# A change to a kernel

A Trainium2 kernel in Tile for eight cores. Each change is traced through the code before it is run; then its result is given, and at the end why.

## The kernel

This version passes the check below. Parts that the changes do not touch are left out, as marked.

~~~python
import numpy as np
import concourse.bass as bass
import concourse.tile as tile
from concourse import mybir
from concourse.libnrt import (
    TRN2_NUM_CORES_PER_NODE,
    PhysicalAddress,
    get_dma_mask_from_physical,
    logical_to_physical_core_id,
)
BF = mybir.dt.bfloat16
F32 = mybir.dt.float32
ACTF = mybir.ActivationFunctionType
ALU = mybir.AluOpType
AX = mybir.AxisListType
ENG = mybir.EngineType
NODE = TRN2_NUM_CORES_PER_NODE
EPS = 1e-5
MAGIC = 12582912.0
GROUPS = [list(range(8))]
def input_shard_spec():
    return {}
def _phys_of(node_parity):
    return [logical_to_physical_core_id(lg, node_parity, trn_type="TRN2") for lg in range(NODE)]
def _bits(mask):
    return [e for e in range(16) if mask >> e & 1]
def _tables():
# ... lines 28 to 33 left out
    mask[0] = np.concatenate([np.tile(own, (1, 2)), np.tile(strict, (1, 2))], axis=0)
    mask[1] = np.concatenate([np.tile(own, (1, 2)), np.tile(own, (1, 2))], axis=0)
# ... lines 36 to 39 left out
    fr = np.tile(fr, (16, 1))
# ... lines 41 to 43 left out
    for p in range(128):
        qsel[p, (p // 8) % 4] = 1.0
    bsel = np.repeat(np.eye(4, dtype=np.float32)[:, :, None], 128, axis=2).astype(bf)
    return bsel, mask.astype(bf), cs.astype(bf), qsel.astype(bf)
LAT = {
    ("PE", "DVE"): 200, ("PE", "ACT"): 200, ("PE", "POOL"): 200, ("DVE", "PE"): 178, ("ACT", "PE"): 176, ("POOL", "PE"): 170,
    ("ACT", "DVE"): 155, ("DVE", "ACT"): 170, ("DVE", "DVE"): 127, ("POOL", "DVE"): 75, ("DVE", "POOL"): 155,
    ("POOL", "POOL"): 100, ("PE", "PE"): 0, ("ACT", "ACT"): 0, ("POOL", "ACT"): 100, ("ACT", "POOL"): 155,
}
class Op:
    def __init__(self, eng, dur, fn, deps, acq, rel, ready, bias):
        self.eng, self.dur, self.fn, self.acq, self.rel, self.ready, self.bias = eng, dur, fn, acq, rel, ready, bias
        self.deps = [d if isinstance(d, tuple) else (d, None) for d in deps if d is not None]
        self.users = []
        self.rank = None
class Hold:
    def __init__(self, kind):
        self.kind, self.slot, self.left = kind, None, 0
class Planner:
    def __init__(self, slots):
        self.ops = []
        self.slots = {k: list(range(n)) for k, n in slots.items()}
    def op(self, eng, dur, fn, *deps, acq=None, rel=None, ready=0, bias=0):
        o = Op(eng, dur, fn, deps, acq, rel, ready, bias)
        if rel is not None:
            rel.left += 1
        for d, _ in o.deps:
            d.users.append(o)
        self.ops.append(o)
        return o
    def lat(self, d, o, extra):
        return LAT[(d.eng, o.eng)] if extra is None else extra
    def run(self):
        for o in reversed(self.ops):
            best = 0
            for u in o.users:
                for d, e in u.deps:
                    if d is o:
                        best = max(best, u.rank + self.lat(o, u, e))
            o.rank = best + o.dur + o.bias
        free = {}
        waiting = {}
        for o in self.ops:
            waiting.setdefault(o.eng, []).append(o)
            free[o.eng] = 0
        for o in self.ops:
            o.end = None
        t, left = 0, len(self.ops)
        releases = []
        while left:
            progressed = False
            nxt = []
            for r in list(releases):
                if r[0] <= t:
                    r[1].left -= 1
                    if r[1].left == 0:
                        self.slots[r[1].kind].append(r[1].slot)
                        self.slots[r[1].kind].sort()
                    releases.remove(r)
                else:
                    nxt.append(r[0])
            for eng, lst in waiting.items():
                if free[eng] > t:
                    nxt.append(free[eng])
                    continue
                cand = []
                for o in lst:
                    if any(d.end is None for d, _ in o.deps):
                        continue
                    rt = max([o.ready] + [d.end + self.lat(d, o, e) for d, e in o.deps])
                    if rt > t:
                        nxt.append(rt)
                        continue
                    if o.acq is not None and not self.slots[o.acq.kind]:
                        continue
                    cand.append(o)
                if cand:
                    o = max(cand, key=lambda c: c.rank)
                    lst.remove(o)
                    if o.acq is not None:
                        o.acq.slot = self.slots[o.acq.kind].pop(0)
                    o.fn()
                    o.start, o.end = t, t + o.dur
                    free[eng] = o.end
                    if o.rel is not None:
                        releases.append((o.end + 180, o.rel))
                        nxt.append(o.end + 180)
                    nxt.append(o.end)
                    left -= 1
                    progressed = True
            if not progressed:
                t = min(n for n in nxt if n > t)
def kernel(tc: tile.TileContext, ins: dict, outs: list) -> None:
# ... lines 137 to 143 left out
    ins = {k: v[tuple(slice(None) for _ in v.shape)] for k, v in ins.items()}
    pools = []
    def pool(**kw):
        g = tc.tile_pool(**kw)
        pools.append(g)
        return g.__enter__()
    K = pool(name="konst", bufs=1)
    W = pool(name="work", bufs=4)
    PP = pool(name="probs", bufs=6)
    PS = pool(name="psum", bufs=1, space=bass.MemoryType.PSUM)
    s_tiles = [PS.tile([128, 2, 512], F32, tag=f"S{i}", name=f"S{i}") for i in range(3)]
    acc_t = PS.tile([128, 512], F32, tag="acc", name="acc")
    mt_t = PS.tile([128, 512], F32, tag="mt", name="mt")
    V, A, G, T = nc.vector, nc.scalar, nc.gpsimd, nc.tensor
    def as_bf(ap):
        return ap.bitcast(BF)
    def acopy(dst, src):
        A.activation(dst, src, ACTF.Copy)
    def mm(o, l, r, start=True, stop=True, skip=False):
        T.matmul(o, lhsT=l, rhs=r, start=start, stop=stop, skip_group_check=skip)
    pid_s = nc.sync.partition_id()
    par_s, bat_s = pid_s % 2, pid_s // 2
    pid_a = nc.scalar.partition_id()
    par_a, bat_a = pid_a % 2, pid_a // 2
    x = ins["L0_attn_x"]
    xk = K.tile([128, 8, 128], BF, name="xk")
    xv = x.rearrange("b (kb r two) d -> b two r kb d", two=2, r=64)
    ident = K.tile([128, 128], BF, name="ident")
    wq = K.tile([128, 1024], BF, name="wq")
    wku = K.tile([32, 128], BF, name="wku")
    wvu = K.tile([32, 128], BF, name="wvu")
    wkd = K.tile([128, 64], BF, name="wkd")
    wvd = K.tile([128, 64], BF, name="wvd")
    xres = K.tile([128, 4, 128], BF, name="xres")
    wo = K.tile([128, 8, 128], BF, name="wo")
    rhs = K.tile([128, 128], BF, name="rhs")
    wkqv = K.tile([128, 3, 128], BF, name="wkqv")
    wo1 = K.tile([128, 128], BF, name="wo1")
    w1 = K.tile([128, 4, 128], BF, name="w1")
    w2 = K.tile([128, 512], BF, name="w2")
    b1r = K.tile([4, 128], BF, name="b1r")
    bsel = K.tile([4, 4, 128], BF, name="bsel")
    b2 = K.tile([1, 128], BF, name="b2")
    maskt = K.tile([128, 128], BF, name="maskt")
    csT = K.tile([128, 2, 2, 4, 128], BF, name="csT")
    qself = K.tile([128, 4], BF, name="qself")
    A.dma_start(out=wq[:], in_=ins["L0_attn_wq"][:, :])
    nc.sync.dma_start(out=xk[0:64, 0:2], in_=xv[bass.ds(bat_s, 1), bass.ds(par_s, 1), :, 0:2, :])
    A.dma_start(out=xk[64:128, 0:2], in_=xv[bass.ds(bat_a, 1), bass.ds(1 - par_a, 1), :, 0:2, :])
    nc.sync.dma_start(out=xk[0:64, 2:8], in_=xv[bass.ds(bat_s, 1), bass.ds(par_s, 1), :, 2:8, :])
    A.dma_start(out=xk[64:128, 2:8], in_=xv[bass.ds(bat_a, 1), bass.ds(1 - par_a, 1), :, 2:8, :])
    G.memset(ident[:], 1.0)
    G.affine_select(
        out=ident[:], in_=ident[:], pattern=[[1, 128]], compare_op=ALU.is_equal, fill=0.0, base=0, channel_multiplier=-1
    )
    G.dma_start(out=wku[:], in_=ins["L0_attn_wk_up"][:, :])
    G.dma_start(out=wkd[:], in_=ins["L0_attn_wk_down"][:, :])
    G.dma_start(out=wvd[:], in_=ins["L0_attn_wv_down"][:, :])
    nc.sync.dma_start(out=maskt[:], in_=t_mask[bass.ds(par_s, 1), :, :])
    nc.sync.dma_start(out=wvu[:], in_=ins["L0_attn_wv_up"][:, :])
    nc.sync.dma_start(out=rhs[:], in_=ins["L0_ffn_rhs"][:, :])
    nc.sync.dma_start(out=wo[:], in_=ins["L0_attn_wo"].rearrange("(h k) d -> k h d", h=8))
    xrv = x.rearrange("b (c r two) d -> b two r c d", two=2, r=128)
    nc.sync.dma_start(out=xres[:], in_=xrv[bass.ds(bat_s, 1), bass.ds(par_s, 1), :, :, :])
    nc.sync.dma_start(out=wkqv[:], in_=ins["L1_attn_W_KQV"].rearrange("(k e) d -> e k d", k=3))
    nc.sync.dma_start(out=wo1[:], in_=ins["L1_attn_W_O"][:, :])
    nc.sync.dma_start(out=qself[:], in_=t_qsel[:, :])
    for half, dyn in ((0, par_s), (1, 1 - par_s)):
        nc.sync.dma_start(out=csT[:, half], in_=t_cs[bass.ds(dyn, 1), :, :, :, :])
    nc.sync.dma_start(out=w1[:], in_=ins["L1_ffn_W1"].rearrange("(b f) e -> f b e", b=4))
    nc.sync.dma_start(out=w2[:], in_=ins["L1_ffn_W2"][:, :])
    nc.sync.dma_start(out=b1r[:], in_=ins["L1_ffn_b1"].rearrange("(b f) -> b f", b=4))
    nc.sync.dma_start(out=b2[:], in_=ins["L1_ffn_b2"].unsqueeze(0))
    nc.sync.dma_start(out=bsel[:], in_=t_bsel[:, :, :])
    pd = [K.tile([128, 2, 2, 256], BF, name=f"pd{i}") for i in range(4)]
    v0 = K.tile([128, 8, 2, 33], BF, name="v0")
    v1 = K.tile([128, 8, 16, 9], BF, name="v1")
    neghalf = K.tile([128, 1], F32, name="neghalf")
    ones_f = K.tile([128, 128], F32, name="ones_f")
    ones_b = K.tile([1, 128], BF, name="ones_b")
    x2T = K.tile([128, 4, 2, 128], BF, name="x2T")
    every = K.tile([128, 4, 8, 128], BF, name="every")
    for t in pd:
        G.memset(t[:, :, :, 0:64], 0.0)
    G.memset(v0[:, :, :, 32:33], 1.0)
    G.memset(neghalf[:], -0.5)
    G.memset(ones_f[:], 1.0)
    G.memset(ones_b[:], 1.0)
    G.memset(v1[:, :, :, 8:9], 1.0)
    G.memset(every[:], 0.0)
    P = Planner({"S": 3, "mt": 1})
    op = P.op
    def S(h):
        return s_tiles[h.slot]
    xT = K.tile([128, 8, 2, 64], BF, name="xT")
    wkuT = K.tile([128, 32], BF, name="wkuT")
    wqT = K.tile([128, 8, 128], BF, name="wqT")
    wqk = K.tile([128, 4, 2, 2, 32], BF, name="wqk")
    wkd4 = K.tile([128, 2, 2, 32], BF, name="wkd4")
    for dup in range(2):
        op("POOL", 150, lambda dup=dup: G.tensor_copy(wkd4[:, :, dup, :], wkd[:].rearrange("p (g l) -> p g l", g=2)), ready=4300)
    wkd_op = P.ops[-1]
    hq = Hold("S")
    def f():
        for h in range(8):
            T.transpose(as_bf(S(hq)[:, h // 4, 128 * (h % 4) // 2 : 128 * (h % 4) // 2 + 64]), wq[:, h * 128 : (h + 1) * 128], ident[:])
    o_wqT = op("PE", 856, f, acq=hq, ready=3200)
    hk = Hold("mt")
    o_kuT = op("PE", 107, lambda: T.transpose(as_bf(mt_t[:, 0:16]), wku[:], ident[0:32, 0:32]), acq=hk, ready=3300)
    c_kuT = op("DVE", 85, lambda: V.tensor_copy(wkuT[:], as_bf(mt_t[:, 0:16])), o_kuT, rel=hk)
    c_wq0 = op("DVE", 331, lambda: V.tensor_copy(wqT[:, 0:4].rearrange("p a b -> p (a b)"), as_bf(S(hq)[:, 0, 0:256])), o_wqT, rel=hq)
    c_wq1 = op("ACT", 478, lambda: acopy(wqT[:, 4:8].rearrange("p a b -> p (a b)"), as_bf(S(hq)[:, 1, 0:256])), o_wqT, rel=hq)
    hx0 = Hold("S")
    def f():
        for i in range(2):
            T.transpose(as_bf(S(hx0)[:, 0, 64 * i : 64 * i + 64]), xk[:, i, :], ident[:])
    o_x0 = op("PE", 214, f, acq=hx0, ready=3800)
    c_x0 = op("DVE", 198, lambda: V.tensor_copy(xT[:, 0:2].rearrange("p a h r -> p (a h r)"), as_bf(S(hx0)[:, 0, 0:128])), o_x0, rel=hx0)
    hqk = Hold("S")
    def f():
        for h in range(8):
            mm(S(hqk)[:, 0, 32 * h : 32 * h + 32], wqT[:, h, :], wkuT[:])
    o_qk = op("PE", 216, f, c_wq0, c_wq1, c_kuT, acq=hqk)
    def qk_src():
        return S(hqk)[:, 0, 0:256].rearrange("p (g j l) -> p j g l", g=2, l=32)
    c_qk0 = op("DVE", 331, lambda: V.tensor_copy(wqk[:, :, :, 0, :], qk_src()), o_qk, rel=hqk)
    c_qk1 = op("ACT", 264, lambda: acopy(wqk[:, :, :, 1, :], qk_src()), o_qk, rel=hqk)
    hx1 = Hold("S")
    def f():
        for i in range(6):
            T.transpose(as_bf(S(hx1)[:, 0, 64 * i : 64 * i + 64]), xk[:, 2 + i, :], ident[:])
    o_x1 = op("PE", 642, f, acq=hx1, ready=4700)
    c_x1 = [
        op("ACT", 372, lambda: acopy(xT[:, 2:5].rearrange("p a h r -> p (a h r)"), as_bf(S(hx1)[:, 0, 0:192])), o_x1, rel=hx1),
        op("DVE", 460, lambda: V.tensor_copy(xT[:, 5:8].rearrange("p a h r -> p (a h r)"), as_bf(S(hx1)[:, 0, 192:384])), o_x1, rel=hx1),
    ]
    k0 = K.tile([128, 1024], BF, name="k0")
    q0 = K.tile([128, 4, 4, 128], BF, name="q0")
    K0, Q0, V0 = [None] * 4, [None] * 4, [None] * 4
    def proj0(c):
        xdep = [c_x0] if c == 0 else ([c_x1[0]] if c == 1 else c_x1)
        h1, h2 = Hold("mt" if c == 0 else "S"), Hold("S")
        on_act = c <= 1
        def b1_():
            return mt_t if c == 0 else S(h1)[:, 0, :]
        def f():
            t = b1_()
            mm(t[:, 0:256], wkd4[:].rearrange("p g u l -> p (g u l)"), xT[:, 2 * c : 2 * c + 2].rearrange("p a h r -> p (a h r)"))
            for i in range(2):
                mm(t[:, 256 + 64 * i : 320 + 64 * i], xT[:, 2 * c + i].rearrange("p h r -> p (h r)"), wvd[:])
        o = op("PE", 320, f, *xdep, wkd_op, acq=h1, ready=5100)
        e = "ACT" if on_act else "DVE"
        cp = acopy if on_act else V.tensor_copy
        K0[c] = op(e, 264 if on_act else 331, lambda: cp(k0[:, c * 256 : (c + 1) * 256], b1_()[:, 0:256]), o, rel=h1)
        V0[c] = op(
            e, 158 if on_act else 198,
            lambda: cp(v0[:, 2 * c : 2 * c + 2, :, 0:32], b1_()[:, 256:384].rearrange("p (a g l) -> p a g l", a=2, g=2)),
            o, rel=h1,
        )
        def f():
            for j in range(4):
                mm(
                    S(h2)[:, j // 2, 128 * (j % 2) : 128 * (j % 2) + 128],
                    wqk[:, j].rearrange("p g u l -> p (g u l)"),
                    xT[:, 2 * c : 2 * c + 2, 0, :],
                )
        o = op("PE", 428, f, *xdep, c_qk0, c_qk1, acq=h2)
        def qcp(cp, j2):
            return lambda: cp(q0[:, c, 2 * j2 : 2 * j2 + 2].rearrange("p j r -> p (j r)"), S(h2)[:, j2, 0:256])
        Q0[c] = [
            op("DVE", 331, qcp(V.tensor_copy, 0), o, rel=h2),
            op("ACT", 264, qcp(acopy, 1), o, rel=h2) if on_act else op("DVE", 331, qcp(V.tensor_copy, 1), o, rel=h2),
        ]
    for c in range(4):
        proj0(c)
    wvo = K.tile([128, 2, 128], BF, name="wvo")
    rhsq = K.tile([128, 128], BF, name="rhsq")
    rsc_b = K.tile([128, 128], F32, name="rsc_b")
    wvuT = K.tile([128, 32], BF, name="wvuT")
    rT = K.tile([128, 128], BF, name="rT")
    def vop(dur, fn, *deps, **kw):
        return op("DVE", dur, fn, *deps, **kw)
    def quantize_ops(src, dep, n, wd):
        am = W.tile([128, 1], F32, tag="am" + n, name="am")
        sc = W.tile([128, 1], F32, tag="sc" + n, name="sc")
        ri = W.tile([128, 1], F32, tag="ri" + n, name="ri")
        y = W.tile([128, 128], F32, tag="qy" + n, name="qy")
        q = W.tile([128, 128], BF, tag="qq" + n, name="qq")
        o = vop(202, lambda: V.tensor_reduce(am[:], src, axis=AX.X, op=ALU.max, apply_absolute_value=True), dep)
        o = osc = vop(69, lambda: V.tensor_scalar(sc[:], am[:], 1e-12, 1.0 / 127.0, op0=ALU.max, op1=ALU.mult), o)
        o = vop(75, lambda: V.reciprocal(ri[:], sc[:]), o)
        o = vop(196, lambda: V.tensor_scalar(y[:], src, ri[:, 0:1], MAGIC, op0=ALU.mult, op1=ALU.add), o)
        o = vop(135, lambda: V.tensor_scalar(y[:], y[:], MAGIC + 127.0, MAGIC - 127.0, op0=ALU.min, op1=ALU.max), o)
        o = vop(135, lambda: V.tensor_scalar(q[:], y[:], MAGIC, None, op0=ALU.subtract), o)
        return o, osc, sc, q
    hA = Hold("S")
    def f():
        T.transpose(as_bf(S(hA)[:, 0, 0:16]), wvu[:], ident[0:32, 0:32])
        T.transpose(as_bf(S(hA)[:, 0, 64:128]), rhs[:], ident[:])
    o = op("PE", 134, f, acq=hA, ready=6300)
    c_vu = vop(81, lambda: V.tensor_copy(wvuT[:], as_bf(S(hA)[:, 0, 0:16])), o, rel=hA)
    c_rT = vop(131, lambda: V.tensor_copy(rT[:], as_bf(S(hA)[:, 0, 64:128])), o, rel=hA)
    o_rq, o_rsc, rsc, rq = quantize_ops(rT[:], c_rT, "r", 0)
    dg = K.tile([128, 128], F32, name="dg")
    o_dg = op("POOL", 400, lambda: G.tensor_scalar(dg[:], ident[:], rsc[:, 0:1], None, op0=ALU.mult), o_rsc)
    hB = Hold("S")
    def f():
        for g in range(2):
            for h in range(4):
                mm(S(hB)[32 * h : 32 * h + 32, 0, 128 * g : 128 * g + 128], wvuT[:], wo[:, 4 * g + h, :], skip=True)
    o = op("PE", 323, f, c_vu, acq=hB, ready=7500)
    c_wvo = vop(331, lambda: V.tensor_copy(wvo[:].rearrange("p g d -> p (g d)"), S(hB)[:, 0, 0:256]), o, rel=hB)
    hC = Hold("S")
    def f():
        T.transpose(as_bf(S(hC)[:, 0, 0:64]), rq[:], ident[:])
        mm(S(hC)[:, 0, 128:256], ones_f[:], dg[:])
    o = op("PE", 533, f, o_rq, o_dg, acq=hC)
    c_rq = vop(131, lambda: V.tensor_copy(rhsq[:], as_bf(S(hC)[:, 0, 0:64])), o, rel=hC)
    c_rsc = vop(198, lambda: V.tensor_copy(rsc_b[:], S(hC)[:, 0, 128:256]), o, rel=hC)
    wT1 = K.tile([128, 5, 128], BF, name="wT1")
    wo1T = K.tile([128, 128], BF, name="wo1T")
    hD = Hold("S")
    def f():
        for i in range(4):
            T.transpose(as_bf(S(hD)[:, 0, 64 * i : 64 * i + 64]), wkqv[:, i, :] if i < 3 else wo1[:], ident[:])
    o = op("PE", 428, f, acq=hD, ready=8800)
    c_wT = vop(
        463, lambda: V.tensor_copy(wT1[:, 0:5:2, :], as_bf(S(hD)[:, 0, 0:192]).rearrange("p (a b) -> p a b", b=128)), o, rel=hD
    )
    c_wo1 = vop(131, lambda: V.tensor_copy(wo1T[:], as_bf(S(hD)[:, 0, 192:256])), o, rel=hD)
    c_rot = None
    for i in range(2):
        d2 = wT1[:, 2 * i + 1, :].rearrange("p (a two) -> p a two", two=2)
        s2 = wT1[:, 2 * i, :].rearrange("p (a two) -> p a two", two=2)
        op("POOL", 332, lambda d2=d2, s2=s2: G.tensor_scalar(d2[:, :, 0], s2[:, :, 1], -1.0, None, op0=ALU.mult), c_wT)
        c_rot = op("POOL", 176, lambda d2=d2, s2=s2: G.tensor_copy(d2[:, :, 1], s2[:, :, 0]), c_wT, (c_rot, 0) if c_rot else None)
    w1T = K.tile([128, 4, 128], BF, name="w1T")
    w2T = K.tile([128, 4, 128], BF, name="w2T")
    c_ffw = {}
    def ternary(key, src, dst, rdy):
        n = key
        rs = K.tile([128, 1], F32, name="rs" + n)
        th = K.tile([128, 3], F32, name="th" + n)
        lo = K.tile([128, 512], BF, name="lo" + n)
        hi = K.tile([128, 512], BF, name="hi" + n)
        wt = K.tile([128, 512], BF, name="wt" + n)
        o = vop(602, lambda: V.tensor_reduce(rs[:], src, axis=AX.X, op=ALU.add, apply_absolute_value=True), ready=rdy)
        h = Hold("mt")
        o = op("PE", 60, lambda: mm(mt_t[:, 0:1], ones_f[:], rs[:]), o, acq=h)
        o = vop(69, lambda: V.tensor_scalar(th[:, 0:1], mt_t[:, 0:1], 1.0 / 65536.0, 1e-8, op0=ALU.mult, op1=ALU.max), o, rel=h)
        o1 = vop(69, lambda: V.tensor_scalar(th[:, 1:2], th[:, 0:1], -0.5, None, op0=ALU.mult), o)
        o2 = vop(69, lambda: V.tensor_scalar(th[:, 2:3], th[:, 0:1], 0.5, None, op0=ALU.mult), o)
        o1 = vop(263, lambda: V.tensor_scalar(lo[:], src, th[:, 1:2], None, op0=ALU.is_lt), o1)
        o2 = vop(263, lambda: V.tensor_scalar(hi[:], src, th[:, 2:3], None, op0=ALU.is_gt), o2)
        o = vop(335, lambda: V.tensor_tensor(wt[:], hi[:], lo[:], op=ALU.subtract), o1, o2)
        h = Hold("mt")
        def f():
            for i in range(4):
                T.transpose(as_bf(mt_t[:, 64 * i : 64 * i + 64]), wt[:, i * 128 : (i + 1) * 128], ident[:])
        o = op("PE", 428, f, o, acq=h)
        c_ffw[key] = vop(331, lambda: V.tensor_copy(dst[:].rearrange("p a b -> p (a b)"), as_bf(mt_t[:, 0:256])), o, rel=h)
    ternary("w1", w1[:].rearrange("p a b -> p (a b)"), w1T, 12000)
    ternary("w2", w2[:], w2T, 12000)
    def layernorm_ops(src, dst, dep, n, psum=False, rel=None):
        st = W.tile([128, 6], F32, tag="st" + n, name="st")
        mv = W.tile([128, 2], F32, tag="mv" + n, name="mv")
        rs = W.tile([128, 1], F32, tag="rs" + n, name="rs")
        o = vop(202, lambda: V.bn_stats(st[:], src()), dep)
        o = vop(75, lambda: V.bn_aggr(mv[:], st[:]), o)
        def f():
            G.tensor_scalar(rs[:], mv[:, 1:2], EPS, None, op0=ALU.add)
            G.tensor_tensor(rs[:], rs[:], neghalf[:], op=ALU.pow)
        o = op("POOL", 790, f, o)
        return vop(
            319 if psum else 196,
            lambda: V.tensor_scalar(dst, src(), mv[:, 0:1], rs[:, 0:1], op0=ALU.subtract, op1=ALU.mult),
            o, rel=rel,
        )
    def through_psum(pe_dur, pe_fn, deps, dve_dur, dve_fn, ready=0):
        h = Hold("mt")
        o = op("PE", pe_dur, pe_fn, *deps, acq=h, ready=ready)
        return vop(dve_dur, dve_fn, o, rel=h)
    k1 = K.tile([128, 8, 2, 64], BF, name="k1")
    q1 = K.tile([128, 4, 4, 128], BF, name="q1")
    x2 = [K.tile([128, 128], BF, name=f"x2_{c}") for c in range(4)]
    x3b = [K.tile([128, 128], BF, name=f"x3b_{c}") for c in range(4)]
    x3T = K.tile([128, 4, 128], BF, name="x3T")
    yo = [K.tile([128, 128], BF, name=f"yo{c}") for c in range(4)]
    K1, Q1, V1, X3T = [None] * 4, [None] * 4, [None] * 4, [None] * 4
    same = _phys_of(0) == _phys_of(1)
    n_arms = NODE if same else 4 * NODE
    def arm_target(arm, r):
        ph = _phys_of(arm.node_id_4 & 1)[arm.logical - arm.logical % 8 + r]
        pa = PhysicalAddress.from_phys(ph)
        return pa, get_dma_mask_from_physical(arm.pa.phys, ph)
    def xchg_x2(c):
        for arm in tc.SwitchCoreId([ENG.Pool], n=n_arms):
            pa, mask = arm_target(arm, (arm.logical % 8) ^ 1)
            eng = _bits(mask)[:16]
            cc.remote_dma(
                x2T[:, c, 1, :], x2T[:, c, 0, :], remote_sem=cc.sems[c], pid=pa.pnc, routing_id=pa.rid,
                dma_engine_mask=sum(1 << e for e in eng),
            )
            cc.wait_inc(cc.sems[c], len(eng), acquire=[x2T[:, c, 1, :]])
    def send_out(c):
        for arm in tc.SwitchCoreId([ENG.Pool], n=n_arms):
            rank = arm.logical % 8
            if rank == 0:
                G.tensor_copy(every[:, c, 0, :], yo[c][:])
                cc.wait_inc(cc.sems[4 + c], 7 * 2, acquire=[every[:, c, :, :]])
            else:
                pa, mask = arm_target(arm, 0)
                eng = _bits(mask)
                eng = [eng[(2 * rank) % len(eng)], eng[(2 * rank + 1) % len(eng)]]
                cc.remote_dma(
                    every[:, c, rank, :], yo[c][:], remote_sem=cc.sems[4 + c], pid=pa.pnc, routing_id=pa.rid,
                    dma_engine_mask=sum(1 << e for e in eng),
                )
        ov = out.rearrange("b (c r p) d -> c r b (p d)", c=4, p=2)
        nc.sync.dma_start(out=ov[c], in_=every[:, c].rearrange("q (b p) d -> q b (p d)", p=2))
    def tail0(c, on, dep):
        onf = on[:].rearrange("p h l -> p (h l)")
        oT = W.tile([128, 2, 128], BF, tag="oT", name="oT")
        r1 = W.tile([128, 128], F32, tag="r1", name="r1")
        x1 = W.tile([128, 128], F32, tag="x1", name="x1")
        qT = W.tile([128, 128], BF, tag="qT", name="qT")
        f0 = W.tile([128, 128], F32, tag="f0", name="f0")
        def f():
            for i in range(2):
                T.transpose(as_bf(mt_t[:, 64 * i : 64 * i + 64]), onf[:, i * 128 : (i + 1) * 128], ident[:])
        o = through_psum(214, f, [dep], 198, lambda: V.tensor_copy(oT[:].rearrange("p a b -> p (a b)"), as_bf(mt_t[:, 0:128])))
        def f():
            for i in range(2):
                mm(mt_t[:, 0:128], oT[:, i, :], wvo[:, i, :], start=i == 0, stop=i == 1)
        o = through_psum(214, f, [o, c_wvo], 202, lambda: V.tensor_tensor(r1[:], mt_t[:, 0:128], xres[:, c, :], op=ALU.add))
        ox1 = layernorm_ops(lambda: r1[:], x1[:], o, "a")
        o, _, sc, q = quantize_ops(x1[:], ox1, "l", 0)
# ... lines 481 to 495 left out
        qa = W.tile([128, 128], BF, tag="qa", name="qa")
        qb = W.tile([128, 128], BF, tag="qb", name="qb")
        qs_ = W.tile([128, 128], BF, tag="qs", name="qs")
        h = Hold("mt")
        def f():
            for i in range(2):
                mm(mt_t[:, i * 128 : (i + 1) * 128], wT1[:, 2 + i, :], x2T[:, c, 0, :])
# ... lines 503 to 518 left out
        ta = W.tile([128, 2, 128], BF, tag="ta", name="ta")
        tb = W.tile([128, 2, 128], BF, tag="tb", name="tb")
        hk = Hold("mt")
        def f():
            for i in range(2):
                mm(mt_t[:, i * 256 : (i + 1) * 256], wT1[:, i, :], x2T[:, c].rearrange("p h r -> p (h r)"))
# ... lines 525 to 537 left out
        def f():
            for i in range(2):
                for h_ in range(2):
                    mm(
                        mt_t[64 * h_ : 64 * h_ + 64, i * 128 : (i + 1) * 128],
                        x2T[:, c, h_, 64 * i : 64 * i + 64], wT1[:, 4, :], skip=True,
                    )
# ... lines 545 to 548 left out
    def tail1a(c, on, dep):
        aT = W.tile([128, 128], BF, tag="aT", name="aT")
        r3 = W.tile([128, 128], F32, tag="r3", name="r3")
# ... lines 552 to 560 left out
        X3T[c] = through_psum(
            107, lambda: T.transpose(as_bf(mt_t[:, 0:64]), x3b[c][:], ident[:]), [o],
            131, lambda: V.tensor_copy(x3T[:, c, :], as_bf(mt_t[:, 0:64])),
        )
    def tail1b(c, last_scores, last_exp):
        h = Hold("S")
        g = W.tile([128, 4, 128], BF, tag="g", name="g")
        def f():
            t = S(h)[:, 0, :]
            mm(t, b1r[:], bsel[:].rearrange("p b r -> p (b r)"), skip=True)
            for b in range(4):
                mm(t[:, 128 * b : 128 * b + 128], w1T[:, b, :], x3T[:, c, :], start=False, skip=True)
        o = op("PE", 855, f, X3T[c], c_ffw["w1"], (last_scores, 0), acq=h)
        o = op("ACT", 480 + (1283 if c == 0 else 0), lambda: A.activation(g[:].rearrange("p b r -> p (b r)"), S(h)[:, 0, :], ACTF.Gelu), o, last_exp)
        def f():
            t = S(h)[:, 1, 0:128]
            mm(t, ident[:], x3b[c][:], stop=False)
            mm(t, ones_b[:], b2[:], start=False, stop=False)
            for b in range(4):
                mm(t, g[:, b, :], w2T[:, b, :], start=False, stop=b == 3)
        o = op("PE", 642, f, o, c_ffw["w2"])
        o = layernorm_ops(lambda: S(h)[:, 1, 0:128], yo[c][:], o, "d", psum=True, rel=h)
        op("POOL", 400, lambda: send_out(c), o)
    pd_use, pf_use = [None] * 4, [None] * 6
    counts = {"pd": 0, "pf": 0}
    state = {"sc": None, "exp": None}
    def batch(layer, c, jobs, diag, acc):
        h = Hold("S")
        box = {}
        def f_sc():
            s = S(h)
            if diag:
                for kb, lo, hi, o0, o1 in ((2 * c + 1, 64, 128, 0, 64), (2 * c, 0, 128, 64, 192)):
                    for i, (kT, heads, q, vs) in enumerate(jobs):
                        mm(s[:, i, 0:384].rearrange("p (u w) -> p u w", u=2)[:, :, o0:o1], kT(kb), q[:, :, lo:hi])
            else:
                for i, (kT, heads, q, vs, kb) in enumerate(jobs):
                    mm(s[:, i, :].rearrange("p (u w) -> p u w", u=4), kT(kb), q)
        kdeps = (K0 if layer == 0 else K1)[: c + 1]
        qdeps = (Q0 if layer == 0 else Q1)[c]
        vdeps = (V0 if layer == 0 else V1)[: c + 1]
        o_sc = op("PE", 520, f_sc, *kdeps, *qdeps, (state["sc"], 0) if state["sc"] else None, acq=h)
        state["sc"] = o_sc
        scale = 128.0**-0.5 if layer == 0 else 8.0**-0.5
        if diag:
            n = counts["pd"]
            counts["pd"] += 1
            p = pd[n % 4]
            prev = pd_use[n % 4]
            def f_exp():
                A.activation(p[:, :, :, 64:256], S(h)[:, :, 0:384].rearrange("p i (u w) -> p i u w", u=2), ACTF.Exp, scale=scale)
# ... lines 612 to 614 left out
        else:
            n = counts["pf"]
            counts["pf"] += 1
            p = PP.tile([128, 2, 4, 128], BF, tag="pf", name="pf")
            prev = pf_use[n % 6]
            def f_exp():
                A.activation(p[:].rearrange("p i u w -> p i (u w)"), S(h)[:], ACTF.Exp, scale=scale)
# ... lines 622 to 644 left out
    for layer in range(2):
        nh, l = ((8, 33), (16, 9))[layer]
        for c in range(4):
# ... lines 648 to 678 left out
            rec = W.tile([128, nh, 1], F32, tag=f"rec{layer}", name="rec")
            on = W.tile([128, nh, l - 1], BF, tag=f"on{layer}", name="on")
# ... lines 681 to 688 left out
            (tail0, tail1a)[layer](c, on, prev_norm)
    for c in range(4):
        tail1b(c, state["sc"], state["exp"])
    with tc.collective(replica_groups=GROUPS, sems=8, shared_outs=[x2T[:, :, 1, :], every[:]]) as cc:
        with tc.manual_schedule(engines={ENG.PE, ENG.Activation, ENG.DVE, ENG.Pool}):
            P.run()
    for g in reversed(pools):
        g.__exit__(None, None, None)
~~~

## The check

Each version is built for the chip and then run in the instruction-level simulator with its race detector on. The run must end, and the outputs must be finite and agree with the reference within bounds. A version can fail by a data race, a semaphore race, a deadlock, NaN or inf, wrong values, a read of memory that it has not written, or a refusal by the build. The simulator fills memory that was never written with NaN and refuses most reads of bytes that still belong to an earlier tile. Tile gives a tile its slot at its first write; tiles of one tag take their slots in the order in which the code first writes them, while other ready work may be reordered; a deadlock over slots is found when the kernel is built.

## Change 1, to the kernel above

~~~diff
--- before.py
+++ after.py
@@ -45,6 +45,9 @@
         qsel[p, (p // 8) % 4] = 1.0
     bsel = np.repeat(np.eye(4, dtype=np.float32)[:, :, None], 128, axis=2).astype(bf)
     return bsel, mask.astype(bf), cs.astype(bf), qsel.astype(bf)
+def P_DESC(o):
+    fs = o.fn.__code__.co_freevars
+    return {n: c.cell_contents for n, c in zip(fs, o.fn.__closure__ or []) if n in ("c","layer","diag")}
 LAT = {
     ("PE", "DVE"): 200, ("PE", "ACT"): 200, ("PE", "POOL"): 200, ("DVE", "PE"): 178, ("ACT", "PE"): 176, ("POOL", "PE"): 170,
     ("ACT", "DVE"): 155, ("DVE", "ACT"): 170, ("DVE", "DVE"): 127, ("POOL", "DVE"): 75, ("DVE", "POOL"): 155,
@@ -53,6 +56,10 @@
 class Op:
     def __init__(self, eng, dur, fn, deps, acq, rel, ready, bias):
         self.eng, self.dur, self.fn, self.acq, self.rel, self.ready, self.bias = eng, dur, fn, acq, rel, ready, bias
+        self.alts = None
+        if isinstance(eng, dict):
+            self.alts, self.eng = eng, next(iter(eng))
+            self.dur = eng[self.eng]
         self.deps = [d if isinstance(d, tuple) else (d, None) for d in deps if d is not None]
         self.users = []
         self.rank = None
@@ -62,9 +69,10 @@
 class Planner:
     def __init__(self, slots):
         self.ops = []
+        self.bias = 0
         self.slots = {k: list(range(n)) for k, n in slots.items()}
-    def op(self, eng, dur, fn, *deps, acq=None, rel=None, ready=0, bias=0):
-        o = Op(eng, dur, fn, deps, acq, rel, ready, bias)
+    def op(self, eng, dur, fn, *deps, acq=None, rel=None, ready=0):
+        o = Op(eng, dur, fn, deps, acq, rel, ready, self.bias)
         if rel is not None:
             rel.left += 1
         for d, _ in o.deps:
@@ -80,12 +88,12 @@
                 for d, e in u.deps:
                     if d is o:
                         best = max(best, u.rank + self.lat(o, u, e))
-            o.rank = best + o.dur + o.bias
+            o.rank = best + o.dur
         free = {}
         waiting = {}
-        for o in self.ops:
-            waiting.setdefault(o.eng, []).append(o)
-            free[o.eng] = 0
+        for eng in ("PE", "DVE", "POOL", "ACT"):
+            waiting[eng] = [o for o in self.ops if eng == o.eng or (o.alts and eng in o.alts)]
+            free[eng] = 0
         for o in self.ops:
             o.end = None
         t, left = 0, len(self.ops)
@@ -118,11 +126,15 @@
                         continue
                     cand.append(o)
                 if cand:
-                    o = max(cand, key=lambda c: c.rank)
-                    lst.remove(o)
+                    o = max(cand, key=lambda c: c.rank + c.bias)
+                    for l in waiting.values():
+                        if o in l:
+                            l.remove(o)
+                    if o.alts:
+                        o.eng, o.dur = eng, o.alts[eng]
                     if o.acq is not None:
                         o.acq.slot = self.slots[o.acq.kind].pop(0)
-                    o.fn()
+                    o.fn(eng) if o.alts else o.fn()
                     o.start, o.end = t, t + o.dur
                     free[eng] = o.end
                     if o.rel is not None:
@@ -163,8 +175,6 @@
         T.matmul(o, lhsT=l, rhs=r, start=start, stop=stop, skip_group_check=skip)
     pid_s = nc.sync.partition_id()
     par_s, bat_s = pid_s % 2, pid_s // 2
-    pid_a = nc.scalar.partition_id()
-    par_a, bat_a = pid_a % 2, pid_a // 2
     x = ins["L0_attn_x"]
     xk = K.tile([128, 8, 128], BF, name="xk")
     xv = x.rearrange("b (kb r two) d -> b two r kb d", two=2, r=64)
@@ -187,11 +197,18 @@
     maskt = K.tile([128, 128], BF, name="maskt")
     csT = K.tile([128, 2, 2, 4, 128], BF, name="csT")
     qself = K.tile([128, 4], BF, name="qself")
+    warm = K.tile([1, 2], F32, name="warm")
+    V.memset(warm[:], 0.0)
     A.dma_start(out=wq[:], in_=ins["L0_attn_wq"][:, :])
+    A.activation(warm[:, 0:1], warm[:, 1:2], ACTF.Exp)
+    A.dma_start(out=wvu[:], in_=ins["L0_attn_wv_up"][:, :])
+    A.dma_start(out=rhs[:], in_=ins["L0_ffn_rhs"][:, :])
+    A.dma_start(out=wo[:], in_=ins["L0_attn_wo"].rearrange("(h k) d -> k h d", h=8))
+    A.dma_start(out=wkqv[:], in_=ins["L1_attn_W_KQV"].rearrange("(k e) d -> e k d", k=3))
     nc.sync.dma_start(out=xk[0:64, 0:2], in_=xv[bass.ds(bat_s, 1), bass.ds(par_s, 1), :, 0:2, :])
-    A.dma_start(out=xk[64:128, 0:2], in_=xv[bass.ds(bat_a, 1), bass.ds(1 - par_a, 1), :, 0:2, :])
+    nc.sync.dma_start(out=xk[64:128, 0:2], in_=xv[bass.ds(bat_s, 1), bass.ds(1 - par_s, 1), :, 0:2, :])
     nc.sync.dma_start(out=xk[0:64, 2:8], in_=xv[bass.ds(bat_s, 1), bass.ds(par_s, 1), :, 2:8, :])
-    A.dma_start(out=xk[64:128, 2:8], in_=xv[bass.ds(bat_a, 1), bass.ds(1 - par_a, 1), :, 2:8, :])
+    nc.sync.dma_start(out=xk[64:128, 2:8], in_=xv[bass.ds(bat_s, 1), bass.ds(1 - par_s, 1), :, 2:8, :])
     G.memset(ident[:], 1.0)
     G.affine_select(
         out=ident[:], in_=ident[:], pattern=[[1, 128]], compare_op=ALU.is_equal, fill=0.0, base=0, channel_multiplier=-1
@@ -200,12 +217,8 @@
     G.dma_start(out=wkd[:], in_=ins["L0_attn_wk_down"][:, :])
     G.dma_start(out=wvd[:], in_=ins["L0_attn_wv_down"][:, :])
     nc.sync.dma_start(out=maskt[:], in_=t_mask[bass.ds(par_s, 1), :, :])
-    nc.sync.dma_start(out=wvu[:], in_=ins["L0_attn_wv_up"][:, :])
-    nc.sync.dma_start(out=rhs[:], in_=ins["L0_ffn_rhs"][:, :])
-    nc.sync.dma_start(out=wo[:], in_=ins["L0_attn_wo"].rearrange("(h k) d -> k h d", h=8))
     xrv = x.rearrange("b (c r two) d -> b two r c d", two=2, r=128)
     nc.sync.dma_start(out=xres[:], in_=xrv[bass.ds(bat_s, 1), bass.ds(par_s, 1), :, :, :])
-    nc.sync.dma_start(out=wkqv[:], in_=ins["L1_attn_W_KQV"].rearrange("(k e) d -> e k d", k=3))
     nc.sync.dma_start(out=wo1[:], in_=ins["L1_attn_W_O"][:, :])
     nc.sync.dma_start(out=qself[:], in_=t_qsel[:, :])
     for half, dyn in ((0, par_s), (1, 1 - par_s)):
@@ -230,9 +243,16 @@
     G.memset(ones_f[:], 1.0)
     G.memset(ones_b[:], 1.0)
     G.memset(v1[:, :, :, 8:9], 1.0)
-    G.memset(every[:], 0.0)
     P = Planner({"S": 3, "mt": 1})
     op = P.op
+    for i in range(4):
+        for j in range(2):
+            op("POOL", 435, lambda i=i, j=j: G.memset(every[:, i, 4 * j : 4 * j + 4], 0.0), ready=4600)
+    def copy_op(n, dst, src, *deps, alts=("DVE", "ACT"), **kw):
+        durs = {"DVE": 65 + n, "ACT": 52 + 0.833 * n}
+        def f(eng):
+            (V.tensor_copy if eng == "DVE" else acopy)(dst() if callable(dst) else dst, src())
+        return op({e: int(durs[e]) for e in alts}, 0, f, *deps, **kw)
     def S(h):
         return s_tiles[h.slot]
     xT = K.tile([128, 8, 2, 64], BF, name="xT")
@@ -241,13 +261,13 @@
     wqk = K.tile([128, 4, 2, 2, 32], BF, name="wqk")
     wkd4 = K.tile([128, 2, 2, 32], BF, name="wkd4")
     for dup in range(2):
-        op("POOL", 150, lambda dup=dup: G.tensor_copy(wkd4[:, :, dup, :], wkd[:].rearrange("p (g l) -> p g l", g=2)), ready=4300)
+        op("DVE", 85, lambda dup=dup: V.tensor_copy(wkd4[:, :, dup, :], wkd[:].rearrange("p (g l) -> p g l", g=2)), ready=3900)
     wkd_op = P.ops[-1]
     hq = Hold("S")
     def f():
         for h in range(8):
             T.transpose(as_bf(S(hq)[:, h // 4, 128 * (h % 4) // 2 : 128 * (h % 4) // 2 + 64]), wq[:, h * 128 : (h + 1) * 128], ident[:])
-    o_wqT = op("PE", 856, f, acq=hq, ready=3200)
+    o_wqT = op("PE", 856, f, acq=hq, ready=3150)
     hk = Hold("mt")
     o_kuT = op("PE", 107, lambda: T.transpose(as_bf(mt_t[:, 0:16]), wku[:], ident[0:32, 0:32]), acq=hk, ready=3300)
     c_kuT = op("DVE", 85, lambda: V.tensor_copy(wkuT[:], as_bf(mt_t[:, 0:16])), o_kuT, rel=hk)
@@ -257,33 +277,36 @@
     def f():
         for i in range(2):
             T.transpose(as_bf(S(hx0)[:, 0, 64 * i : 64 * i + 64]), xk[:, i, :], ident[:])
-    o_x0 = op("PE", 214, f, acq=hx0, ready=3800)
+    o_x0 = op("PE", 214, f, acq=hx0, ready=4400)
     c_x0 = op("DVE", 198, lambda: V.tensor_copy(xT[:, 0:2].rearrange("p a h r -> p (a h r)"), as_bf(S(hx0)[:, 0, 0:128])), o_x0, rel=hx0)
     hqk = Hold("S")
     def f():
         for h in range(8):
-            mm(S(hqk)[:, 0, 32 * h : 32 * h + 32], wqT[:, h, :], wkuT[:])
-    o_qk = op("PE", 216, f, c_wq0, c_wq1, c_kuT, acq=hqk)
-    def qk_src():
-        return S(hqk)[:, 0, 0:256].rearrange("p (g j l) -> p j g l", g=2, l=32)
-    c_qk0 = op("DVE", 331, lambda: V.tensor_copy(wqk[:, :, :, 0, :], qk_src()), o_qk, rel=hqk)
-    c_qk1 = op("ACT", 264, lambda: acopy(wqk[:, :, :, 1, :], qk_src()), o_qk, rel=hqk)
+            for i in range(2):
+                mm(S(hqk)[:, i, 32 * h : 32 * h + 32], wqT[:, h, :], wkuT[:])
+    o_qk = op("PE", 432, f, c_wq0, c_wq1, c_kuT, acq=hqk)
+    def qk_src(i):
+        return S(hqk)[:, i, 0:256].rearrange("p (g j l) -> p j g l", g=2, l=32)
+    c_qk0 = op("DVE", 331, lambda: V.tensor_copy(wqk[:, :, :, 0, :], qk_src(0)), o_qk, rel=hqk)
+    c_qk1 = op("ACT", 264, lambda: acopy(wqk[:, :, :, 1, :], qk_src(1)), o_qk, rel=hqk)
     hx1 = Hold("S")
     def f():
         for i in range(6):
             T.transpose(as_bf(S(hx1)[:, 0, 64 * i : 64 * i + 64]), xk[:, 2 + i, :], ident[:])
-    o_x1 = op("PE", 642, f, acq=hx1, ready=4700)
+    o_x1 = op("PE", 642, f, acq=hx1, ready=6000)
     c_x1 = [
-        op("ACT", 372, lambda: acopy(xT[:, 2:5].rearrange("p a h r -> p (a h r)"), as_bf(S(hx1)[:, 0, 0:192])), o_x1, rel=hx1),
-        op("DVE", 460, lambda: V.tensor_copy(xT[:, 5:8].rearrange("p a h r -> p (a h r)"), as_bf(S(hx1)[:, 0, 192:384])), o_x1, rel=hx1),
+        copy_op(
+            128, xT[:, 2 * c : 2 * c + 2].rearrange("p a h r -> p (a h r)"),
+            lambda c=c: as_bf(S(hx1)[:, 0, 128 * (c - 1) : 128 * c]), o_x1, rel=hx1,
+        )
+        for c in range(1, 4)
     ]
     k0 = K.tile([128, 1024], BF, name="k0")
     q0 = K.tile([128, 4, 4, 128], BF, name="q0")
     K0, Q0, V0 = [None] * 4, [None] * 4, [None] * 4
     def proj0(c):
-        xdep = [c_x0] if c == 0 else ([c_x1[0]] if c == 1 else c_x1)
+        xdep = [c_x0] if c == 0 else [c_x1[c - 1]]
         h1, h2 = Hold("mt" if c == 0 else "S"), Hold("S")
-        on_act = c <= 1
         def b1_():
             return mt_t if c == 0 else S(h1)[:, 0, :]
         def f():
@@ -291,14 +314,10 @@
             mm(t[:, 0:256], wkd4[:].rearrange("p g u l -> p (g u l)"), xT[:, 2 * c : 2 * c + 2].rearrange("p a h r -> p (a h r)"))
             for i in range(2):
                 mm(t[:, 256 + 64 * i : 320 + 64 * i], xT[:, 2 * c + i].rearrange("p h r -> p (h r)"), wvd[:])
-        o = op("PE", 320, f, *xdep, wkd_op, acq=h1, ready=5100)
-        e = "ACT" if on_act else "DVE"
-        cp = acopy if on_act else V.tensor_copy
-        K0[c] = op(e, 264 if on_act else 331, lambda: cp(k0[:, c * 256 : (c + 1) * 256], b1_()[:, 0:256]), o, rel=h1)
-        V0[c] = op(
-            e, 158 if on_act else 198,
-            lambda: cp(v0[:, 2 * c : 2 * c + 2, :, 0:32], b1_()[:, 256:384].rearrange("p (a g l) -> p a g l", a=2, g=2)),
-            o, rel=h1,
+        o = op("PE", 320, f, *xdep, wkd_op, acq=h1, ready=4500)
+        K0[c] = copy_op(256, k0[:, c * 256 : (c + 1) * 256], lambda: b1_()[:, 0:256], o, rel=h1)
+        V0[c] = copy_op(
+            128, v0[:, 2 * c : 2 * c + 2, :, 0:32], lambda: b1_()[:, 256:384].rearrange("p (a g l) -> p a g l", a=2, g=2), o, rel=h1
         )
         def f():
             for j in range(4):
@@ -308,11 +327,11 @@
                     xT[:, 2 * c : 2 * c + 2, 0, :],
                 )
         o = op("PE", 428, f, *xdep, c_qk0, c_qk1, acq=h2)
-        def qcp(cp, j2):
-            return lambda: cp(q0[:, c, 2 * j2 : 2 * j2 + 2].rearrange("p j r -> p (j r)"), S(h2)[:, j2, 0:256])
         Q0[c] = [
-            op("DVE", 331, qcp(V.tensor_copy, 0), o, rel=h2),
-            op("ACT", 264, qcp(acopy, 1), o, rel=h2) if on_act else op("DVE", 331, qcp(V.tensor_copy, 1), o, rel=h2),
+            copy_op(
+                256, q0[:, c, 2 * j2 : 2 * j2 + 2].rearrange("p j r -> p (j r)"), lambda j2=j2: S(h2)[:, j2, 0:256], o, rel=h2
+            )
+            for j2 in range(2)
         ]
     for c in range(4):
         proj0(c)
@@ -340,9 +359,9 @@
     def f():
         T.transpose(as_bf(S(hA)[:, 0, 0:16]), wvu[:], ident[0:32, 0:32])
         T.transpose(as_bf(S(hA)[:, 0, 64:128]), rhs[:], ident[:])
-    o = op("PE", 134, f, acq=hA, ready=6300)
-    c_vu = vop(81, lambda: V.tensor_copy(wvuT[:], as_bf(S(hA)[:, 0, 0:16])), o, rel=hA)
-    c_rT = vop(131, lambda: V.tensor_copy(rT[:], as_bf(S(hA)[:, 0, 64:128])), o, rel=hA)
+    o = op("PE", 134, f, acq=hA, ready=5000)
+    c_vu = copy_op(32, wvuT[:], lambda: as_bf(S(hA)[:, 0, 0:16]), o, rel=hA)
+    c_rT = copy_op(128, rT[:], lambda: as_bf(S(hA)[:, 0, 64:128]), o, rel=hA)
     o_rq, o_rsc, rsc, rq = quantize_ops(rT[:], c_rT, "r", 0)
     dg = K.tile([128, 128], F32, name="dg")
     o_dg = op("POOL", 400, lambda: G.tensor_scalar(dg[:], ident[:], rsc[:, 0:1], None, op0=ALU.mult), o_rsc)
@@ -351,26 +370,26 @@
         for g in range(2):
             for h in range(4):
                 mm(S(hB)[32 * h : 32 * h + 32, 0, 128 * g : 128 * g + 128], wvuT[:], wo[:, 4 * g + h, :], skip=True)
-    o = op("PE", 323, f, c_vu, acq=hB, ready=7500)
-    c_wvo = vop(331, lambda: V.tensor_copy(wvo[:].rearrange("p g d -> p (g d)"), S(hB)[:, 0, 0:256]), o, rel=hB)
+    o = op("PE", 323, f, c_vu, acq=hB, ready=6600)
+    c_wvo = copy_op(256, wvo[:].rearrange("p g d -> p (g d)"), lambda: S(hB)[:, 0, 0:256], o, rel=hB)
     hC = Hold("S")
     def f():
         T.transpose(as_bf(S(hC)[:, 0, 0:64]), rq[:], ident[:])
         mm(S(hC)[:, 0, 128:256], ones_f[:], dg[:])
     o = op("PE", 533, f, o_rq, o_dg, acq=hC)
-    c_rq = vop(131, lambda: V.tensor_copy(rhsq[:], as_bf(S(hC)[:, 0, 0:64])), o, rel=hC)
-    c_rsc = vop(198, lambda: V.tensor_copy(rsc_b[:], S(hC)[:, 0, 128:256]), o, rel=hC)
+    c_rq = copy_op(128, rhsq[:], lambda: as_bf(S(hC)[:, 0, 0:64]), o, rel=hC)
+    c_rsc = copy_op(128, rsc_b[:], lambda: S(hC)[:, 0, 128:256], o, rel=hC)
     wT1 = K.tile([128, 5, 128], BF, name="wT1")
     wo1T = K.tile([128, 128], BF, name="wo1T")
     hD = Hold("S")
     def f():
         for i in range(4):
             T.transpose(as_bf(S(hD)[:, 0, 64 * i : 64 * i + 64]), wkqv[:, i, :] if i < 3 else wo1[:], ident[:])
-    o = op("PE", 428, f, acq=hD, ready=8800)
-    c_wT = vop(
-        463, lambda: V.tensor_copy(wT1[:, 0:5:2, :], as_bf(S(hD)[:, 0, 0:192]).rearrange("p (a b) -> p a b", b=128)), o, rel=hD
+    o = op("PE", 428, f, acq=hD, ready=9000)
+    c_wT = copy_op(
+        384, wT1[:, 0:5:2, :], lambda: as_bf(S(hD)[:, 0, 0:192]).rearrange("p (a b) -> p a b", b=128), o, rel=hD
     )
-    c_wo1 = vop(131, lambda: V.tensor_copy(wo1T[:], as_bf(S(hD)[:, 0, 192:256])), o, rel=hD)
+    c_wo1 = copy_op(128, wo1T[:], lambda: as_bf(S(hD)[:, 0, 192:256]), o, rel=hD)
     c_rot = None
     for i in range(2):
         d2 = wT1[:, 2 * i + 1, :].rearrange("p (a two) -> p a two", two=2)
@@ -402,8 +421,10 @@
                 T.transpose(as_bf(mt_t[:, 64 * i : 64 * i + 64]), wt[:, i * 128 : (i + 1) * 128], ident[:])
         o = op("PE", 428, f, o, acq=h)
         c_ffw[key] = vop(331, lambda: V.tensor_copy(dst[:].rearrange("p a b -> p (a b)"), as_bf(mt_t[:, 0:256])), o, rel=h)
+    P.bias = 20000
     ternary("w1", w1[:].rearrange("p a b -> p (a b)"), w1T, 12000)
     ternary("w2", w2[:], w2T, 12000)
+    P.bias = 0
     def layernorm_ops(src, dst, dep, n, psum=False, rel=None):
         st = W.tile([128, 6], F32, tag="st" + n, name="st")
         mv = W.tile([128, 2], F32, tag="mv" + n, name="mv")
@@ -428,7 +449,7 @@
     x2 = [K.tile([128, 128], BF, name=f"x2_{c}") for c in range(4)]
     x3b = [K.tile([128, 128], BF, name=f"x3b_{c}") for c in range(4)]
     x3T = K.tile([128, 4, 128], BF, name="x3T")
-    yo = [K.tile([128, 128], BF, name=f"yo{c}") for c in range(4)]
+    yo = K.tile([128, 4, 128], BF, name="yo")
     K1, Q1, V1, X3T = [None] * 4, [None] * 4, [None] * 4, [None] * 4
     same = _phys_of(0) == _phys_of(1)
     n_arms = NODE if same else 4 * NODE
@@ -445,22 +466,23 @@
                 dma_engine_mask=sum(1 << e for e in eng),
             )
             cc.wait_inc(cc.sems[c], len(eng), acquire=[x2T[:, c, 1, :]])
-    def send_out(c):
+    def send_out(c0, c1, k):
         for arm in tc.SwitchCoreId([ENG.Pool], n=n_arms):
             rank = arm.logical % 8
             if rank == 0:
-                G.tensor_copy(every[:, c, 0, :], yo[c][:])
-                cc.wait_inc(cc.sems[4 + c], 7 * 2, acquire=[every[:, c, :, :]])
+                G.tensor_copy(every[:, c0:c1, 0, :], yo[:, c0:c1, :])
+                cc.wait_inc(cc.sems[4 + k], 7 * 2, acquire=[every[:, c0:c1, :, :]])
             else:
                 pa, mask = arm_target(arm, 0)
                 eng = _bits(mask)
                 eng = [eng[(2 * rank) % len(eng)], eng[(2 * rank + 1) % len(eng)]]
                 cc.remote_dma(
-                    every[:, c, rank, :], yo[c][:], remote_sem=cc.sems[4 + c], pid=pa.pnc, routing_id=pa.rid,
+                    every[:, c0:c1, rank, :], yo[:, c0:c1, :], remote_sem=cc.sems[4 + k], pid=pa.pnc, routing_id=pa.rid,
                     dma_engine_mask=sum(1 << e for e in eng),
                 )
         ov = out.rearrange("b (c r p) d -> c r b (p d)", c=4, p=2)
-        nc.sync.dma_start(out=ov[c], in_=every[:, c].rearrange("q (b p) d -> q b (p d)", p=2))
+        for c in range(c0, c1):
+            nc.sync.dma_start(out=ov[c], in_=every[:, c].rearrange("q (b p) d -> q b (p d)", p=2))
     def tail0(c, on, dep):
         onf = on[:].rearrange("p h l -> p (h l)")
         oT = W.tile([128, 2, 128], BF, tag="oT", name="oT")
@@ -566,21 +588,26 @@
         h = Hold("S")
         g = W.tile([128, 4, 128], BF, tag="g", name="g")
         def f():
-            t = S(h)[:, 0, :]
-            mm(t, b1r[:], bsel[:].rearrange("p b r -> p (b r)"), skip=True)
+            mm(S(h)[:, 0, :], b1r[:], bsel[:].rearrange("p b r -> p (b r)"), skip=True)
+        o = op("PE", 427, f, c_ffw["w1"], (last_scores, 0), (X3T[c], -600), acq=h)
+        def f():
             for b in range(4):
-                mm(t[:, 128 * b : 128 * b + 128], w1T[:, b, :], x3T[:, c, :], start=False, skip=True)
-        o = op("PE", 855, f, X3T[c], c_ffw["w1"], (last_scores, 0), acq=h)
-        o = op("ACT", 480 + (1283 if c == 0 else 0), lambda: A.activation(g[:].rearrange("p b r -> p (b r)"), S(h)[:, 0, :], ACTF.Gelu), o, last_exp)
-        def f():
-            t = S(h)[:, 1, 0:128]
-            mm(t, ident[:], x3b[c][:], stop=False)
-            mm(t, ones_b[:], b2[:], start=False, stop=False)
+                mm(S(h)[:, 0, 128 * b : 128 * b + 128], w1T[:, b, :], x3T[:, c, :], start=False, skip=True)
+        o = op("PE", 428, f, X3T[c], o)
+        t_ = lambda: S(h)[:, 1, 0:128]
+        def f():
+            mm(t_(), ident[:], x3b[c][:], stop=False)
+            mm(t_(), ones_b[:], b2[:], start=False, stop=False)
+        o2 = op("PE", 214, f, o)
+        o = op(
+            "ACT", 480 + (1283 if c == 0 else 0),
+            lambda: A.activation(g[:].rearrange("p b r -> p (b r)"), S(h)[:, 0, :], ACTF.Gelu), o, last_exp,
+        )
+        def f():
             for b in range(4):
-                mm(t, g[:, b, :], w2T[:, b, :], start=False, stop=b == 3)
-        o = op("PE", 642, f, o, c_ffw["w2"])
-        o = layernorm_ops(lambda: S(h)[:, 1, 0:128], yo[c][:], o, "d", psum=True, rel=h)
-        op("POOL", 400, lambda: send_out(c), o)
+                mm(t_(), g[:, b, :], w2T[:, b, :], start=False, stop=b == 3)
+        o = op("PE", 428, f, o, o2, c_ffw["w2"])
+        return layernorm_ops(t_, yo[:, c, :], o, "d", psum=True, rel=h)
     pd_use, pf_use = [None] * 4, [None] * 6
     counts = {"pd": 0, "pf": 0}
     state = {"sc": None, "exp": None}
@@ -599,7 +626,7 @@
         kdeps = (K0 if layer == 0 else K1)[: c + 1]
         qdeps = (Q0 if layer == 0 else Q1)[c]
         vdeps = (V0 if layer == 0 else V1)[: c + 1]
-        o_sc = op("PE", 520, f_sc, *kdeps, *qdeps, (state["sc"], 0) if state["sc"] else None, acq=h)
+        o_sc = op("PE", 450, f_sc, *kdeps, *qdeps, (state["sc"], 0) if state["sc"] else None, acq=h)
         state["sc"] = o_sc
         scale = 128.0**-0.5 if layer == 0 else 8.0**-0.5
         if diag:
@@ -686,10 +713,16 @@
                 ),
                 o,
             )
+            P.bias = 20000 if layer == 1 and c < 3 else 0
             (tail0, tail1a)[layer](c, on, prev_norm)
+            P.bias = 0
+    outs_ = []
     for c in range(4):
-        tail1b(c, state["sc"], state["exp"])
-    with tc.collective(replica_groups=GROUPS, sems=8, shared_outs=[x2T[:, :, 1, :], every[:]]) as cc:
+        P.bias = -3000 if c < 3 else 0
+        outs_.append(tail1b(c, state["sc"], state["exp"]))
+    op("POOL", 500, lambda: send_out(0, 3, 0), *outs_[:3])
+    op("POOL", 400, lambda: send_out(3, 4, 1), outs_[3])
+    with tc.collective(replica_groups=GROUPS, sems=6, shared_outs=[x2T[:, :, 1, :], every[:]]) as cc:
         with tc.manual_schedule(engines={ENG.PE, ENG.Activation, ENG.DVE, ENG.Pool}):
             P.run()
     for g in reversed(pools):
~~~

### Trace

1. The diff in order.
   - `P_DESC`: a helper, no caller printed.
   - `Op`/`Planner`: `alts` allows two engines; `bias` moves from the rank sum to the choice among candidates.
   - `pid_a` is dropped; the `xk[64:128]` loads move to the sync queue; `wvu`, `rhs`, `wo`, `wkqv` move to the scalar queue; `warm` [1,2] is added.
   - `G.memset(every[:], 0.0)` becomes eight planner ops on POOL.
   - `copy_op` replaces fixed-engine copies; `wkd4` copies go to DVE; `hqk` uses two banks; `c_x1` becomes three copies.
   - `yo` becomes one [128,4,128] tile; `send_out(c0, c1, k)` sends groups, with `sems=6`.
   - `tail1b` is split into more ops; biases are added; the scores duration becomes 450.

2. Planner with `alts`. An op is listed under each allowed engine. On choice it is removed from every list, then `o.eng, o.dur` are set and `o.fn(eng)` runs once. `left` falls once. The possible pairs from DVE or ACT to PE, ACT, DVE and POOL are all keys of `LAT`. `rel.left` is counted at creation, so three `c_x1` copies give `hx1.left = 3` and the slot returns after the third. This closes.

3. Can an op without users be emitted too late? `wkd_op = P.ops[-1]` is only the dup=1 copy; dup=0 has no user and rank 85. On DVE, `o_wqT` runs on PE from 3150 to 4006, so `c_wq0` is not ready before 4206. At 3900 dup=1 runs to 3985, and dup=0 from 3985 to 4070. The reader in `proj0(0)` needs `c_x0`: 4400+214+200 = 4814 at the earliest, +198+178 = 5190. Both halves of `wkd4` are emitted before the reader, so Tile records true dependencies. The priority gap does no harm here.

4. Loads and warm. `V.memset(warm[:], 0.0)` writes both elements before `A.activation(warm[:, 0:1], warm[:, 1:2], ACTF.Exp)`. No printed line still names `pid_a`. The moved loads retain their tiles, and each one is traced before its reader. `bass.ds(1 - par_s, 1)` uses the sync engine's own value. This closes.

5. Copies on two engines. `K0[c]` and `V0[c]` may now read one PSUM bank from DVE and ACT at once. The Trainium skill's PSUM page warns that even two reads of one bank and quadrant by different engines collide. Tile serializes a same-bank pair of two engines within a tensor, and these are one tensor, so the planner's overlap becomes a semaphore. ScalarE may read bf16 from PSUM, as in `c_wT`; destinations are in SBUF. Shapes agree: `as_bf(S(hx1)[:, 0, 128*(c-1):128*c])` has 256 bf16 and `xT[:, 2c:2c+2]` has 2·2·64 = 256. Lambdas bind `c` or `j2` by default, or use a per-call closure.

6. `hqk`. Sixteen matmuls write columns 32h..32h+31 of banks 0 and 1. None accumulates, so each `first_mm` clearing bits does no harm. `qk_src(0)` and `qk_src(1)` read equal data. This closes.

7. `tail1b`. Bank 0: the bias matmul covers all 512 columns with start=True, then four add with start=False after it. Bank 1: `ident`, then `ones_b`, then four `g` matmuls, ordered by `o2`. The Gelu reads bank 0. The dependency `(X3T[c], -600)` still demands that X3T is planned, and the early matmul reads only `b1r` and `bsel`. Can held S slots starve? Acquisition follows the last scores; the remaining chain needs `mt` through `c_ffw`, and no other S. The slots drain in turn; this closes.

8. Output groups. Semaphores are `cc.sems[0..3]` for the exchange and 4, 5 for the groups: six in all. Each of seven senders uses two engines once per group, hence 14, agreeing with `7 * 2`. Shapes are [128,3,128] and then [128,1,128] on both sides. `send_out(0, 3, 0)` depends on `outs_[:3]`, the second on `outs_[3]`. No fault in the counts.

9. `every`. Before, `G.memset(every[:], 0.0)` was traced before `with tc.collective(... shared_outs=[x2T[:, :, 1, :], every[:]]) as cc:`. Now `op("POOL", 435, lambda i=i, j=j: G.memset(every[:, i, 4 * j : 4 * j + 4], 0.0), ready=4600)` only stores a lambda; the memset is traced by `P.run()`, inside the collective. The eight ops cover i = 0..3 and both halves, so every byte is zeroed locally; on a core other than 0 the output DMA reads zeros, not NaN. With about 3480 ns of POOL work from 4600, the planner emits them far ahead of the sends.

10. What orders core 0's memsets against writes from other cores? Core 2 runs `cc.remote_dma(every[:, c0:c1, rank, :], yo[:, c0:c1, :], ...)` into core 0's `every[:, 0:3, 2, :]`. Core 0's memset of `every[:, 0, 0:4]` writes the same bytes for c = 0. Core 0's `wait_inc(cc.sems[4 + k], 14, ...)` orders accesses after the arrival, and the memset is before it. What is needed is an edge from core 0's memset to core 2's send.

11. Does the pair exchange supply it? `xchg_x2` goes to `(arm.logical % 8) ^ 1`: 0 with 1, 2 with 3, 4 with 5, 6 with 7. Only core 1 hears from core 0; core 0's sends follow the memsets at best for it. Cores 2 to 7 receive nothing from core 0 through the printed exchanges. Planner times are estimates on each core and order nothing across cores.

12. Does the collective supply it? Peers wait for its ready signals. For a ready signal to cover the memset, it must follow it. A signal tied to entry covers accesses traced before the `with`, as the old memset was; the new ones come after. The printed lines do not show the signal's exact point, so this edge is likely absent but not certain. The old local write inside the region, `G.tensor_copy(every[:, c, 0, :], yo[c][:])`, touches only slot 0, which no peer writes, so it lacked this exposure.

13. Weighing. Planner, banks, slots, shapes and semaphore counts close. What remains is the memset of a shared output moved inside the collective: core 0's zeroing and the remote writes from cores 2 to 7 hit the same bytes with no printed edge. In simulated time the memsets would come first, so values would probably be right; a race detector would object to the missing order. The forecast is a data race on `every`, with the uncertainty lying in where the ready signal is raised.

Verdict before the run: it fails with a data race (chance of passing: 32 in 100).

### Result

The version was refused by the build.

~~~text
AssertionError: expected contiguous dims after the partition dim: ap=[[4096, 128], [1024, 3], [1, 128]]
~~~

## Why change 1 failed

Another version passed the same check. Against the failing version (the hunks that bear on the fault; 2 others are left out):

~~~diff
--- before.py
+++ after.py
@@ -235,7 +235,7 @@
     ones_f = K.tile([128, 128], F32, name="ones_f")
     ones_b = K.tile([1, 128], BF, name="ones_b")
     x2T = K.tile([128, 4, 2, 128], BF, name="x2T")
-    every = K.tile([128, 4, 8, 128], BF, name="every")
+    every = [K.tile([128, 8, 128], BF, name=f"every{c}") for c in range(4)]
     for t in pd:
         G.memset(t[:, :, :, 0:64], 0.0)
     G.memset(v0[:, :, :, 32:33], 1.0)
@@ -243,11 +243,10 @@
     G.memset(ones_f[:], 1.0)
     G.memset(ones_b[:], 1.0)
     G.memset(v1[:, :, :, 8:9], 1.0)
+    for t in every:
+        V.memset(t[:], 0.0)
     P = Planner({"S": 3, "mt": 1})
     op = P.op
-    for i in range(4):
-        for j in range(2):
-            op("POOL", 435, lambda i=i, j=j: G.memset(every[:, i, 4 * j : 4 * j + 4], 0.0), ready=4600)
     def copy_op(n, dst, src, *deps, alts=("DVE", "ACT"), **kw):
         durs = {"DVE": 65 + n, "ACT": 52 + 0.833 * n}
         def f(eng):
@@ -466,23 +465,22 @@
                 dma_engine_mask=sum(1 << e for e in eng),
             )
             cc.wait_inc(cc.sems[c], len(eng), acquire=[x2T[:, c, 1, :]])
-    def send_out(c0, c1, k):
+    def send_out(c):
         for arm in tc.SwitchCoreId([ENG.Pool], n=n_arms):
             rank = arm.logical % 8
             if rank == 0:
-                G.tensor_copy(every[:, c0:c1, 0, :], yo[:, c0:c1, :])
-                cc.wait_inc(cc.sems[4 + k], 7 * 2, acquire=[every[:, c0:c1, :, :]])
+                G.tensor_copy(every[c][:, 0, :], yo[c][:])
+                cc.wait_inc(cc.sems[4 + c], 7 * 2, acquire=[every[c][:]])
             else:
                 pa, mask = arm_target(arm, 0)
                 eng = _bits(mask)
                 eng = [eng[(2 * rank) % len(eng)], eng[(2 * rank + 1) % len(eng)]]
                 cc.remote_dma(
-                    every[:, c0:c1, rank, :], yo[:, c0:c1, :], remote_sem=cc.sems[4 + k], pid=pa.pnc, routing_id=pa.rid,
+                    every[c][:, rank, :], yo[c][:], remote_sem=cc.sems[4 + c], pid=pa.pnc, routing_id=pa.rid,
                     dma_engine_mask=sum(1 << e for e in eng),
                 )
         ov = out.rearrange("b (c r p) d -> c r b (p d)", c=4, p=2)
-        for c in range(c0, c1):
-            nc.sync.dma_start(out=ov[c], in_=every[:, c].rearrange("q (b p) d -> q b (p d)", p=2))
+        nc.sync.dma_start(out=ov[c], in_=every[c][:].rearrange("q (b p) d -> q b (p d)", p=2))
     def tail0(c, on, dep):
         onf = on[:].rearrange("p h l -> p (h l)")
         oT = W.tile([128, 2, 128], BF, tag="oT", name="oT")
@@ -720,9 +718,9 @@
     for c in range(4):
         P.bias = -3000 if c < 3 else 0
         outs_.append(tail1b(c, state["sc"], state["exp"]))
-    op("POOL", 500, lambda: send_out(0, 3, 0), *outs_[:3])
-    op("POOL", 400, lambda: send_out(3, 4, 1), outs_[3])
-    with tc.collective(replica_groups=GROUPS, sems=6, shared_outs=[x2T[:, :, 1, :], every[:]]) as cc:
+    for c in range(4):
+        op("POOL", 400, lambda c=c: send_out(c), outs_[c])
+    with tc.collective(replica_groups=GROUPS, sems=8, shared_outs=[x2T[:, :, 1, :]] + [e[:] for e in every]) as cc:
         with tc.manual_schedule(engines={ENG.PE, ENG.Activation, ENG.DVE, ENG.Pool}):
             P.run()
     for g in reversed(pools):
~~~

The refused pattern identifies the access. `every` is `[128, 4, 8, 128]`, so a partition row holds 4·8·128 = 4096 elements and one step of `c` is 8·128 = 1024. `every[:, c0:c1, rank, :]` with `send_out(0, 3, 0)` gives `[[4096, 128], [1024, 3], [1, 128]]`: three runs of 128 with gaps of 896. That is the message exactly.

The rule comes from the message: dims after the partition dim must be contiguous. The message names no call. The likely one is `cc.remote_dma(every[:, c0:c1, rank, :], yo[:, c0:c1, :], ...)`. Its source is `[[512, 128], [1, 384]]`, which is contiguous, and so is the `acquire` range, 3·1024 elements. The rank-0 `G.tensor_copy` names the same pattern, but `G.tensor_copy(d2[:, :, 1], s2[:, :, 0])` is a strided Pool copy in the passing kernel. The strided `x2T[:, :, 1, :]` in `shared_outs` also builds there.

The original kernel sent one `c` at a time, so `every[:, c, rank, :]` had a single run of 128; that protected it. The repair restores this with `every[c][:, rank, :]`, one `op` per `c` and `sems=8`. This cures the refusal: the strided operand is gone. The grouped send is given up with it.

On a chip. The build refuses this version, so no program exists and nothing reaches a chip.

The trace in hindsight. Step 8 went wrong. It compared only shapes, "[128,3,128] and then [128,1,128] on both sides", and closed with "No fault in the counts", assuming that equal shapes make a legal remote operand. The strides were never written down. The printed declaration gives 1024 between consecutive `c` and only 128 elements taken at each; `yo[:, c0:c1, :]` packs its 384. Both original `remote_dma` calls used a single contiguous run per partition, so the grouped destination was a new operand form to test against the builder's rule.

Steps 9 to 13 then built the forecast on the deferred memset, with step 12 admitting that the point of the ready signal was not shown. No run shows a race there: the build stopped first (not run). The passing version does not carry that exposure, since `V.memset(t[:], 0.0)` stands before `with tc.collective`.

To carry over. When sends over one index are merged into a slice of it, write out the [step, count] list of both `remote_dma` operands: fixing an inner index such as `rank` leaves gaps, and equal shapes do not show them.
